# A change to a kernel

A Trainium2 kernel in Tile. Each change is traced through the code before it is run; then its result is given, and at the end why.

## The inputs

From the reference program:

~~~python
kernel_name = 'mk_adaln_attn_ffn_d1_seqx_r4_c226a1'
~~~

The reference program's inputs, by name, type and shape:

~~~text
x: float32 [8, 512, 256]
cond_1024: float32 [8, 256]
L0_cond_gate_w: float32 [768, 4]
L0_cond_gate_b: float32 [4]
L0_cond_time_w: float32 [256, 8]
L0_cond_time_b: float32 [8]
L0_cond_ew1: float32 [4, 256, 1024]
L0_cond_eb1: float32 [4, 1024]
L0_cond_ew2: float32 [4, 1024, 256]
L0_cond_eb2: float32 [4, 256]
L0_cond_sw1: float32 [256, 1024]
L0_cond_sb1: float32 [1024]
L0_cond_sw2: float32 [1024, 256]
L0_cond_sb2: float32 [256]
L0_attn_Wq: float32 [256, 512]
L0_attn_Wk: float32 [256, 512]
L0_attn_Wv: float32 [256, 512]
L0_attn_betas: float32 [1, 8, 1, 64]
L0_attn_Wo: float32 [512, 256]
L0_cond2_w_q: float32 [256, 256]
L0_cond2_b_q: float32 [256]
L0_cond2_w_k: float32 [256, 256]
L0_cond2_b_k: float32 [256]
L0_cond2_w_v: float32 [256, 256]
L0_cond2_b_v: float32 [256]
L0_cond2_w_o: float32 [256, 256]
L0_cond2_b_o: float32 [256]
L0_cond2_w_f1: float32 [256, 1024]
L0_cond2_b_f1: float32 [1024]
L0_cond2_w_f2: float32 [1024, 256]
L0_cond2_b_f2: float32 [256]
L0_cond2_w_ada: float32 [256, 1536]
L0_cond2_b_ada: float32 [1536]
L0_ffn_wqkv: float32 [2, 256, 1536]
L0_ffn_q_scale: float32 [2, 64]
L0_ffn_k_scale: float32 [2, 64]
L0_ffn_wo: float32 [2, 512, 256]
L0_ffn_ln_g: float32 [2, 256]
L0_ffn_ln_b: float32 [2, 256]
L0_ffn_w1: float32 [2, 256, 1364]
L0_ffn_b1: float32 [2, 1364]
L0_ffn_w2: float32 [2, 682, 256]
L0_ffn_b2: float32 [2, 256]
~~~

## The kernel

This version passes the check below. Parts that the changes do not touch are left out, as marked.

~~~python
import math
from contextlib import ExitStack
import numpy as np
import concourse.bass as bass
import concourse.tile as tile
from concourse import mybir
from concourse.masks import make_identity
from concourse._compat import with_exitstack
F32 = mybir.dt.float32
BF16 = mybir.dt.bfloat16
AF = mybir.ActivationFunctionType
ALU = mybir.AluOpType
AX = mybir.AxisListType
PSUM = bass.MemoryType.PSUM
P = 128
NB, SEQ, DIM = 8, 512, 256
NT = SEQ // P
NE, HID = 4, 1024
TOPK = 2
NFC = HID // P
HEAD, WRIST = SEQ // 3, 2 * (SEQ // 3)
AH, ADK, NSEG = 8, 64, 8
CH, CHD = 16, 16
LH, LDK = 8, 64
GHID = int(DIM * 4 * 2 / 3)
NGC = -(-GHID // P)
TAIL = GHID - (NGC - 1) * P
GATE_AT = 64
W1_COLS = 2 * (NGC - 1) * P + GATE_AT + TAIL
NEG = -1e30
BEGIN_AHEAD = 43
HEADS_AHEAD = 9
END_AT = 3
TILES_AHEAD = 3
PROJECT_AT = 7
SHIFT_BEATS = 4
def _beta(a, b):
    return math.exp(math.lgamma(a) + math.lgamma(b) - math.lgamma(a + b))
BETA_RATIO = _beta(CHD / 2, 0.5) / _beta(DIM / 2, 0.5)
EPS = 1e-7
MAX_TANH = float(np.float32(1.0 - 1e-5))
MAX_LEN = math.atanh(MAX_TANH)
E_ROW = 4 * HID + NFC
C_BF1 = 0
C_LAYER = C_BF1 + NFC
LAYER_COLS = 4 + 2 * NGC
N_COLS = C_LAYER + 2 * LAYER_COLS
class Core:
    def __init__(self, tc):
        self.tc, self.nc = tc, tc.nc
    def mm(self, out, lhsT, rhs, start=True, stop=True):
        self.nc.tensor.matmul(out, lhsT=lhsT, rhs=rhs, start=start, stop=stop)
    def tr(self, out, in_):
        n = in_.shape[0]
        self.nc.tensor.transpose(out, in_, self.ident[:n, :n])
HOLD, URGENT, BULK = "hold", "urgent", "bulk"
def pipeline(tasks):
    tasks, live, hold = iter(tasks), [], False
    while True:
        if not hold:
            live += [t for t in [next(tasks, None)] if t is not None]
        if not live:
            return
        said = [(t, next(t, StopIteration)) for t in live]
        live = [t for t, r in said if r is not StopIteration]
        hold = any(r is HOLD for _, r in said)
def persistent(k, pool):
    nc = k.nc
    k.X = pool.tile([P, NB * NT, DIM], F32, name="X")
    k.ident = pool.tile([P, P], F32, name="ident")
    k.ones = pool.tile([NB, P], F32, name="ones")
    k.mhalf = pool.tile([P, 1], F32, name="mhalf")
    make_identity(nc, k.ident)
    nc.vector.memset(k.ones, 1.0)
    nc.vector.memset(k.mhalf, -0.5)
    k.cols = pool.tile([P, N_COLS], F32, name="cols")
def load_x(k, A):
    for b in range(NB):
        eng = k.nc.sync if b % 2 == 0 else k.nc.scalar
        eng.dma_start(
            out=k.X[:, b * NT : (b + 1) * NT, :],
            in_=A["x"][b].rearrange("(t p) d -> p t d", p=P),
        )
def conditioning(k, A, gate):
    nc, tc = k.nc, k.tc
    k.pick = gate.tile([P, NB, TOPK, 4], F32, name="pick")
    k.erow = gate.tile([P, NB, TOPK], mybir.dt.int32, name="erow")
    k.w5T = gate.tile([NE + 1, NB], F32, name="w5T")
    with tc.tile_pool(name="c0", bufs=1, side="right") as p, tc.tile_pool(
        name="c0ps", bufs=1, space=PSUM
    ) as ps:
        cond = p.tile([NB, DIM], F32, name="cond")
        gsum = p.tile([P, NT, 3], F32, name="gsum")
        gw = p.tile([P, 3, 2, NE], F32, name="gw")
        tw = p.tile([P, 2, 2 * NE], F32, name="tw")
        rows = p.tile([1, 3 * NE + 6 * DIM], F32, name="rows0")
        wada = p.tile([P, 2, 6 * DIM], F32, name="wada")
        ada8 = p.tile([NB, 6 * DIM], F32, name="ada8")
        num = p.tile([P, NE + 1], F32, name="num")
# ... lines 100 to 110 left out
        sil = p.tile([NB, DIM], F32, name="sil")
        nc.scalar.activation(sil, cond, AF.Silu)
        cT_ps = ps.tile([P, 2, 2, NB], F32, name="cT_ps")
# ... lines 114 to 116 left out
        cT = p.tile([P, 2, 2, NB], F32, name="cT")
        nc.vector.tensor_copy(cT, cT_ps)
        for i in range(3):
            ada_ps = ps.tile([NB, 2 * DIM], F32, name="ada_ps", tag="ada", bufs=2)
# ... lines 121 to 129 left out
        agg_ps = ps.tile([P, 2, NB, 3], F32, name="agg_ps")
# ... lines 131 to 140 left out
        agg = p.tile([P, 2, 3, NB], F32, name="agg")
        nc.vector.tensor_copy(agg.rearrange("p c g b -> p c b g"), agg_ps)
        mod_ps = ps.tile([NB, 3 * NE], F32, name="mod_ps")
# ... lines 144 to 149 left out
        mod = p.tile([NB, 3 * NE], F32, name="mod")
        nc.vector.tensor_copy(mod, mod_ps)
        lg = p.tile([NB, NE], F32, name="lg")
# ... lines 153 to 156 left out
        st = p.tile([NB, 4], F32, name="st")
        nc.vector.tensor_reduce(st[:, 0:1], lg, AX.X, ALU.max, negate=True)
        sc = p.tile([NB, NE], F32, name="sc")
        nc.scalar.activation(sc, lg, AF.Exp, bias=st[:, 0:1])
# ... lines 161 to 163 left out
        rank = p.tile([NB, NE], F32, name="rank")
        beat = p.tile([NB, NE], F32, name="beat")
# ... lines 166 to 174 left out
        w5 = p.tile([NB, NE + 1], F32, name="w5")
# ... lines 176 to 182 left out
        wT_ps = ps.tile([NE + 1, NB], F32, name="wT_ps")
        k.tr(wT_ps, w5)
        nc.vector.tensor_copy(k.w5T, wT_ps)
        q = p.tile([NB, TOPK, 4], F32, name="q")
        for j in range(TOPK):
            w, e = q[:, j, 2:3], q[:, j, 3:4]
            nc.vector.tensor_scalar(beat, rank, float(j), None, ALU.is_equal)
            both = p.tile([NB, 2, NE], F32, name=f"both{j}")
# ... lines 191 to 197 left out
        diag = p.tile([NB, NB, TOPK * 4], F32, name="diag")
# ... lines 199 to 203 left out
        px_ps = ps.tile([P, NB, TOPK, 4], F32, name="px_ps")
# ... lines 205 to 211 left out
def mixture(k, A, wS, pw, eb2, mask5):
    nc, tc = k.nc, k.tc
    with tc.tile_pool(name="a", bufs=2, side="right") as p, tc.tile_pool(
        name="aps", bufs=1, space=PSUM
    ) as ps:
        ones = p.tile([P, SEQ], F32, name="ones_row", bufs=1)
        nc.gpsimd.memset(ones, 1.0)
        for b in range(NB):
            wR = []
            for j in range(TOPK):
                w = pw.tile([P, E_ROW], F32, tag="wR", name="wR", bufs=3)
# ... lines 223 to 229 left out
            wm = p.tile([P, TOPK, SEQ], F32, tag="wm", name="wm")
# ... lines 231 to 235 left out
            xT = p.tile([P, 2, SEQ], F32, tag="xT", name="xT")
            for kc in range(2):
                tp = ps.tile([P, SEQ], F32, tag="tp", name="tp", bufs=1)
# ... lines 239 to 244 left out
            py = [ps.tile([P, SEQ], F32, tag="py", name="py", bufs=4) for _ in range(2)]
            todo = []
            def second(j, fc, hT):
                w2 = (wS if j < 0 else wR[j])[:, 2 * HID : 4 * HID]
                w2 = w2.rearrange("p (f d) -> p f d", f=NFC)
                for oc in range(2):
                    k.mm(
                        py[oc],
                        w2[:, fc, oc * P : (oc + 1) * P],
                        hT,
                        j < 0 and fc == 0,
                        False,
                    )
            for j in range(-1, TOPK):
                w = wS if j < 0 else wR[j]
                w1 = w[:, : 2 * HID].rearrange("p (c f) -> p c f", c=2)
                for fc in range(NFC):
                    ph = ps.tile([P, SEQ], F32, tag="ph", name="ph", bufs=3)
                    hT = p.tile([P, SEQ], F32, tag="hT", name="hT", bufs=4)
# ... lines 264 to 275 left out
            m5 = p.tile([NE + 1, SEQ], F32, tag="m5", name="m5")
# ... lines 277 to 280 left out
def memory_attention(k, wB, betas):
# ... lines 282 to 286 left out
    np_ = AH // 2
    with tc.tile_pool(name="b", bufs=2) as p, tc.tile_pool(
        name="bps", bufs=2, space=PSUM
    ) as ps:
        gate = p.tile([P, 2, AH * ADK], F32, name="gate", bufs=1)
        nc.scalar.activation(gate[:, 0, :], betas, AF.Sigmoid)
        nc.vector.tensor_scalar(gate[:, 1, :], gate[:, 0, :], -1.0, 1.0, ALU.mult, ALU.add)
        vg = p.tile([P, NT, np_, 129], F32, name="vg", bufs=1)
        nc.vector.memset(vg[:, :, :, 64:65], 1.0)
        v1 = [p.tile([P, NT, AH, 65], F32, name=f"v1{i}", bufs=1) for i in range(2)]
        for i in range(2):
            nc.vector.memset(v1[i][:, :, :, 64:65], 1.0)
        pr = p.tile([P, AH, P], F32, name="pr", bufs=1)
        nc.gpsimd.memset(pr, 0.0)
        st = p.tile([P, NSEG, np_, 130], F32, name="st", bufs=1)
# ... lines 302 to 304 left out
        T = {}
        def big(name):
            return ps.tile([P, 1024], F32, tag="big", name=name, bufs=3)
        def small(name):
            return ps.tile([P, 512], F32, tag="small", name=name, bufs=2)
        def elu1(src, out):
            e = p.tile([P, SEQ], F32, tag="e", name="e")
            nc.scalar.activation(e, src, AF.Exp)
            nc.gpsimd.tensor_scalar_min(e, e, 1.0)
            nc.vector.scalar_tensor_tensor(out, src, 0.0, e, ALU.max, ALU.add)
        def project(b):
            qT = p.tile([P, np_, SEQ], F32, tag="qT", name="qT", bufs=1)
            kT = p.tile([P, np_, SEQ], F32, tag="kT", name="kT", bufs=1)
            sqT = p.tile([P, np_, SEQ], F32, tag="sqT", name="sqT", bufs=1)
            sk = p.tile([P, NT, AH * ADK], F32, tag="sk", name="sk", bufs=1)
            T[b] = qT, kT, sqT
            xT = k.ccT[:, b]
            todo = []
            def flip(pair, skT):
                tp = small("skt")
                for t in range(NT):
                    k.tr(tp[:, t * P : (t + 1) * P], skT[:, t * P : (t + 1) * P])
                nc.scalar.copy(
                    sk[:, :, pair * P : (pair + 1) * P], tp.rearrange("p (t f) -> p t f", t=NT)
                )
            for pair in range(np_):
                f = slice(pair * P, (pair + 1) * P)
                for w, dst in ((wk, kT), (wq, qT)):
# ... lines 333 to 335 left out
                    if w is wk:
                        skT = p.tile([P, SEQ], F32, tag="skT", name="skT")
# ... lines 338 to 377 left out
        def attend(b, t):
# ... lines 379 to 400 left out
            mx = p.tile([P, 2, np_], F32, tag="mx", name="mx")
            nc.vector.tensor_reduce(mx, sc, AX.X, ALU.max)
            sb = p.tile([P, 2, np_, 64], F32, tag="sb", name="sb")
# ... lines 404 to 410 left out
            rd = p.tile([P, np_, 2], F32, tag="rd", name="rd")
            nc.vector.reciprocal(rd, nd[:, :, 64:66])
            att = p.tile([P, np_, 2, 64], F32, tag="att", name="att", bufs=3)
# ... lines 414 to 421 left out
            prT = p.tile([P, AH, P], F32, tag="prTs", name="prTs", bufs=1)
# ... lines 423 to 430 left out
            rl = p.tile([P, AH], F32, tag="rl", name="rl")
            nc.vector.reciprocal(rl, dot[:, :, 64])
            d = p.tile([P, AH, 64], F32, tag="d", name="d")
# ... lines 434 to 440 left out
            attT = p.tile([P, 4, P], F32, tag="attTs", name="attTs")
# ... lines 442 to 451 left out
        def tasks():
            for b in range(NB):
                yield project(b)
                for t in range(NT):
                    yield attend(b, t)
        pipeline(tasks())
def rsqrt_steps(nc, x, y, t):
    bits = lambda a: a.bitcast(mybir.dt.int32)
    nc.vector.tensor_scalar(bits(y), bits(x), -0.5, float(0x5F3759DF), ALU.mult, ALU.add)
    for i in range(3):
        if i:
            yield
        nc.vector.tensor_mul(t, x, y)
        nc.vector.scalar_tensor_tensor(t, t, -0.5, y, ALU.mult, ALU.mult)
        nc.vector.scalar_tensor_tensor(y, t, 1.5, y, ALU.add, ALU.mult)
def rsqrt(nc, x, y, t):
    for _ in rsqrt_steps(nc, x, y, t):
        pass
def returned(gen):
    while True:
        try:
            next(gen)
        except StopIteration as end:
            yield end.value
            return
        yield None
class Norms:
    def __init__(self, k, pool, name):
        self.k, self.pool, self.name = k, pool, name
    def new(self, n, tag):
        bufs = 1 if n > 3 * NT and tag != "h2" else 2
        return self.pool.tile([P, n], F32, tag=f"{self.name}_{tag}{n}", name=tag, bufs=bufs)
    def inverse(self, n2, tag):
        nc, w = self.k.nc, n2.shape[1]
        c, r = self.new(w, f"{tag}c"), self.new(w, f"{tag}r")
        nc.vector.tensor_scalar_max(c, n2, EPS * EPS)
        if w <= NT:
            nc.gpsimd.tensor_tensor(r, c, self.k.mhalf.to_broadcast([P, w]), ALU.pow)
            yield
        else:
            yield from rsqrt_steps(nc, c, r, self.new(w, f"{tag}t"))
        return c, r
    def length(self, n2, tag):
        c, r = yield from self.inverse(n2, tag)
        n = self.new(n2.shape[1], f"{tag}n")
        self.k.nc.vector.tensor_mul(n, c, r)
        return n, r
    def shorten(self, n2, by=1.0, tag="sh"):
        _, r = yield from self.inverse(n2, tag)
        self.k.nc.vector.tensor_scalar(r, r, MAX_LEN * by, by, ALU.mult, ALU.min)
        return r
# ... lines 503 to 525 left out
def hyperbolic(k, wC, rows):
    nc, tc = k.nc, k.tc
    D = DIM
    wqkv = wC[:, : 6 * D].rearrange("p (c f) -> p c f", c=2)
    wo = wC[:, 6 * D : 8 * D].rearrange("p (c f) -> p c f", c=2)
    w1 = wC[:, 8 * D : 16 * D].rearrange("p (c f) -> p c f", c=2)
    w2 = wC[:, 16 * D :].rearrange("p (c f) -> p c f", c=NFC)
    b_qkv, b_o, b_f2 = rows[:, : 3 * D], rows[:, 3 * D : 4 * D], rows[:, 4 * D :]
    nq = CH // 4
    with tc.tile_pool(name="c", bufs=1, side="right") as p, tc.tile_pool(
        name="csm", bufs=2, side="right"
    ) as sm, tc.tile_pool(name="cps", bufs=1, space=PSUM) as ps:
        qk_tok = [p.tile([P, 2, NT, 4, 32], F32, name=f"qk_tok{i}") for i in range(2)]
        v_aug = [p.tile([P, NT, 4, 32], F32, name=f"v_aug{i}") for i in range(4)]
# ... lines 540 to 544 left out
        ones = p.tile([P, 1], F32, name="ones_col")
        nc.gpsimd.memset(ones, 1.0)
        S, Q = {}, {}
        norms = {n: Norms(k, sm, n) for n in ("b", "m", "e0", "e1")}
        def bank(name):
            return ps.tile([P, 512], F32, tag="bank", name=name, bufs=7)
        def ada_rows(b, lo, n, tag):
            out = p.tile([P, n, D], F32, tag=tag, name=tag)
            nc.sync.dma_start(
                out=out.rearrange("p n d -> p (n d)"),
                in_=k.ada[b : b + 1, lo * D : (lo + n) * D].to_broadcast([P, n * D]),
            )
            return out
        def square_sum(src, out):
            junk = p.tile([P, D], F32, tag="junk", name="junk")
            nc.scalar.activation(junk, src, AF.Square, accum_out=out)
        def dot(a, b, out):
            junk = p.tile([P, D], F32, tag="junkv", name="junkv")
            nc.vector.scalar_tensor_tensor(
                junk, a, 1.0, b, ALU.mult, ALU.mult, accum_out=out
            )
        def modulated(nm, xs, sh, sc, v):
# ... lines 567 to 575 left out
            x2 = sm.tile([P, NT], F32, tag=f"{nm.name}_x2", name="x2", bufs=4)
# ... lines 577 to 605 left out
        def flip(src):
            out = p.tile([P, 2, SEQ], F32, tag="vT", name="vT", bufs=2)
            for kc in range(2):
                tp = bank("flip")
                for t in range(NT):
                    k.tr(tp[:, t * P : (t + 1) * P], src[:, t, kc * P : (kc + 1) * P])
                yield URGENT
                nc.vector.tensor_copy(out[:, kc, :], tp)
            return out
        def sums(xs, u, gate, acc, evict, ready):
            u2, a2, xa = acc
            made, left = {}, [NT]
            def rest():
                for t in range(NT + 1):
                    while t < NT and t not in made:
# ... lines 621 to 631 left out
            for t in range(NT):
                while not ready(t):
                    yield URGENT
                out = p.tile([P, D], F32, tag="u1", name="u1", bufs=3)
# ... lines 636 to 675 left out
        def tiles(b):
            return [k.X[:, b * NT + t, :] for t in range(NT)]
        def begin(b):
            nm = norms["b"]
            rows = ada_rows(b, 0, 2, "ada_a")
            v = p.tile([P, NT, D], F32, tag="v_b", name="v")
# ... lines 682 to 684 left out
            u = p.tile([P, NT, 3 * D], F32, tag="u_b", name="u", bufs=2)
# ... lines 686 to 688 left out
            for i in range(len(halves) + 4):
# ... lines 690 to 696 left out
                if i >= 3 and i % 2 and i // 2 - 1 < NT:
                    t = i // 2 - 1
                    sq[t] = p.tile([P, 3 * D], F32, tag="sq", name="sq")
# ... lines 700 to 724 left out
        def heads(g):
# ... lines 726 to 742 left out
            for i in range(3):
                if i:
                    dst = p.tile([P, SEQ], F32, tag="qk"[i - 1] + "T", name="qkT", bufs=2)
# ... lines 746 to 755 left out
        def attention():
            pend = []
            def values(g, jt, pts, oT):
                for h in range(4):
                    k.mm(
                        oT[32 * h : 32 * h + 32, :],
                        v_aug[g % 4][:, jt, h, :],
                        pts[h // 2][:, h % 2, :],
                        jt == 0,
                        jt == NT - 1,
                    )
                if jt == NT - 1:
                    start(finish(g, oT))
            def finish(g, oT):
                yield URGENT
                oS = p.tile([P, SEQ], F32, tag="oS", name="oS", bufs=2)
# ... lines 772 to 779 left out
                rl = sm.tile([P, NT, 4], F32, tag="rl", name="rl")
                nc.vector.reciprocal(rl, tp[:, :, :, CHD])
                if a == 0:
                    S[b]["o"] = p.tile([P, NT, D], F32, tag="o", name="o", bufs=2)
# ... lines 784 to 791 left out
            for g in range(NB * nq):
                qT, kT = Q.pop(g)
                oT = ps.tile([P, SEQ], F32, tag="oT", name="oT")
                for jt in range(NT):
# ... lines 796 to 801 left out
                    for h in range(4):
                        if h % 2 == 0:
                            pts.append(p.tile([P, 2, SEQ], F32, tag="pt", name="pt", bufs=4))
# ... lines 805 to 814 left out
        def middle(b):
# ... lines 816 to 818 left out
            for t in range(NT + 1):
# ... lines 820 to 825 left out
                if t < NT:
                    sq = p.tile([P, D], F32, tag="sqm", name="sqm")
# ... lines 828 to 847 left out
            def project():
                for t in range(NT):
                    pps[t] = bank("wo")[:, :D]
                    for kc in range(2):
                        k.mm(pps[t], oT[:, kc, t * P : (t + 1) * P], wo[:, kc, :], kc == 0, kc == 1)
                    yield
            def evict(t, out):
                nc.vector.tensor_add(out, pps[t], b_o)
# ... lines 856 to 861 left out
            yield from joined(nm, xs, x2, o, acc)
            waiting.append(b)
        def end(b):
            nm, xs = norms[f"e{b % 2}"], tiles(b)
            rows = ada_rows(b, 3, 2, "ada_e")
            v = p.tile([P, NT, D], F32, tag="v_e", name="v", bufs=2)
# ... lines 868 to 873 left out
            uT = p.tile([P, NFC, SEQ], F32, tag="uT", name="uT")
            sq = p.tile([P, SEQ], F32, tag="sqs", name="sqs")
            pps, sqs, f2, made, summed = {}, {}, {}, [], []
            acc = [nm.new(NT, f"j_{i}") for i in ("u2", "a2", "xa")]
            def f1():
                for fc in range(NFC + 1):
                    if fc:
                        i = fc - 1
                        bias = k.cols[:, C_BF1 + i : C_BF1 + i + 1]
                        nc.vector.tensor_scalar(uT[:, i, :], pps.pop(i), bias, None, ALU.add)
                        made.append(i)
                    if fc < NFC:
                        pp = pps[fc] = bank("f1")
                        for kc in range(2):
                            k.mm(pp, w1[:, kc, fc * P : (fc + 1) * P], vT[:, kc, :], kc == 0, kc == 1)
                    yield URGENT
            def squares():
                for i in range(NFC + 1):
                    while i < NFC and i not in made:
                        yield BULK
                    yield BULK
                    if i > 1:
                        nc.gpsimd.tensor_add(sq, sq, sqs.pop(i - 1))
                    if i < NFC:
                        if i:
                            sqs[i] = p.tile([P, SEQ], F32, tag="sq1", name="sq1", bufs=2)
                        nc.scalar.activation(sqs[i] if i else sq, uT[:, i, :], AF.Square)
                summed.append(True)
            def project():
                for t in range(NT):
                    pp = bank("f2")[:, :D]
                    for fc in range(NFC):
                        k.mm(
                            pp, uT[:, fc, t * P : (t + 1) * P], w2[:, fc, :], fc == 0, fc == NFC - 1
                        )
                        if fc == NFC // 2 - 1:
                            yield
                    f2[t] = pp
                    yield
# ... lines 913 to 928 left out
            def evict(t, out):
                nc.vector.scalar_tensor_tensor(
                    out, f2[t], f[:, t : t + 1], b_f2, ALU.mult, ALU.add
                )
# ... lines 933 to 936 left out
        n = 8 * nq
        live, waiting = [], []
        def start(f):
            live.append([f, None])
        def advance():
            for s in sorted(live, key=lambda s: (URGENT, None, BULK).index(s[1])):
                s[1] = next(s[0], HOLD)
            live[:] = [s for s in live if s[1] is not HOLD]
        steps = attention()
        for i in range(-BEGIN_AHEAD, NB * n + 2):
# ... lines 947 to 950 left out
            if (i + HEADS_AHEAD) % 8 == 0 and 0 <= i + HEADS_AHEAD < NB * n:
                start(heads((i + HEADS_AHEAD) // 8))
            if waiting and (i % n == END_AT or i > (NB - 1) * n):
                start(end(waiting.pop(0)))
            advance()
        while live or waiting:
            if waiting:
                start(end(waiting.pop(0)))
            advance()
class Beats:
    def __init__(self):
        self.live = []
    def start(self, f):
        self.live.append([f, None])
    def advance(self):
        for s in sorted(self.live, key=lambda s: (URGENT, None, BULK).index(s[1])):
            s[1] = next(s[0], HOLD)
        self.live[:] = [s for s in self.live if s[1] is not HOLD]
def windowed(k, A, out):
    nc, tc = k.nc, k.tc
    np_ = LH // 2
    I, D = LH * LDK, DIM
    nt = 2 * NB * NT
    beats = Beats()
    with tc.tile_pool(name="d", bufs=1) as p, tc.tile_pool(
        name="dsm", bufs=2
    ) as sm, tc.tile_pool(name="dps", bufs=1, space=PSUM) as ps:
        win32 = p.tile([P, 2 * P], F32, tag="scl", name="win32")
        nc.gpsimd.dma_start(out=win32, in_=A["cst_win"])
        win = p.tile([P, 2, 2 * P], BF16, name="win")
        identb = p.tile([P, P], BF16, name="identb")
        for i in range(2):
            nc.vector.tensor_copy(win[:, i, :], win32)
        nc.vector.tensor_copy(identb, k.ident)
        W, S = {}, {}
        def bank(name):
            return ps.tile([P, 512], F32, tag="bank", name=name, bufs=8)
        def load_attention(l):
            wqkv = p.tile([P, 2, 3 * I], F32, tag="wqkv", name="wqkv", bufs=2)
            nc.sync.dma_start(out=wqkv, in_=A["w_qkv"][l].rearrange("p (c f) -> p c f", c=2))
            wo = p.tile([P, 4, D], F32, tag="wo", name="wo", bufs=2)
            nc.scalar.dma_start(
                out=wo, in_=A["w_d"][l][:, : 4 * D].rearrange("p (c f) -> p c f", c=4)
            )
            rot = p.tile([P, NT, 4 * LDK], F32, tag="rot", name="rot", bufs=2)
            nc.gpsimd.dma_start(out=rot, in_=A["cst_rot"].rearrange("p t a b d -> p t (a b d)"))
            scl = p.tile([P, 4 * LDK], F32, tag="scl", name="scl")
            nc.gpsimd.dma_start(out=scl, in_=A["qk_scale"][l].to_broadcast([P, 4 * LDK]))
            for t in range(NT):
                nc.gpsimd.tensor_mul(rot[:, t, :], rot[:, t, :], scl)
            W["qkv", l], W["wo", l] = wqkv, wo
            W["rot", l] = rot.rearrange("p t (a b d) -> p t a b d", a=2, b=2)
        def load_ffn(l):
            w1 = p.tile([P, 2, W1_COLS], F32, tag="w1", name="w1")
            w2 = p.tile([P, NGC, D], F32, tag="w2", name="w2w")
            m = 4 * D + 2 * W1_COLS
            nc.sync.dma_start(
                out=w1, in_=A["w_d"][l][:, 4 * D : m].rearrange("p (c f) -> p c f", c=2)
            )
            nc.scalar.dma_start(
                out=w2, in_=A["w_d"][l][:, m:].rearrange("p (c f) -> p c f", c=NGC)
            )
            b2 = p.tile([P, D], F32, tag="b2", name="b2")
            nc.gpsimd.dma_start(out=b2, in_=A["rows_d"][l].to_broadcast([P, D]))
            W["w1", l], W["w2", l], W["b2", l] = w1, w2, b2
        def project(m):
            n, t = divmod(m, NT)
            l, b = divmod(n, NB)
            if t == 0 and b == 0:
                load_attention(l)
            wqkv, rot = W["qkv", l], W["rot", l]
            if t == 0:
                hT = p.tile([P, 2, SEQ + 2], F32, tag="hT", name="hT", bufs=2)
                nc.gpsimd.memset(hT[:, 1, 0:1], 0.0)
                S["hT"] = hT
                S["kT", n] = p.tile([P, np_, SEQ], F32, tag="kT", name="kT", bufs=2)
# ... lines 1027 to 1033 left out
            def project_to(i):
                o = bank("qkv"[i])
                for kc in range(2):
                    k.mm(
                        o,
                        hT[:, kc, 1 - kc + t * P : 1 - kc + (t + 1) * P],
                        wqkv[:, kc, i * I : (i + 1) * I],
                        kc == 0,
                        kc == 1,
                    )
                return o
            def tmp(name):
                return p.tile([P, 2 * I], F32, tag="tmp", name=name, bufs=3)
# ... lines 1047 to 1051 left out
            qk = p.tile([P, 2 * I], F32, tag="qk", name="qk")
# ... lines 1053 to 1064 left out
            v = S["v", m] = p.tile([P, I], F32, tag="v", name="v", bufs=5)
# ... lines 1066 to 1074 left out
            ss = sm.tile([P, 2 * LH], F32, tag="ss", name="ss")
            nc.vector.reduce_sum(ss, sq.rearrange("p (h d) -> p h d", d=LDK), AX.X)
            nc.vector.tensor_scalar_max(ss, ss, 1e-24)
            rn = S["rn", m] = sm.tile([P, 2 * LH], F32, tag="rn", name="rn", bufs=4)
            yield
            for _ in rsqrt_steps(nc, ss, rn, sm.tile([P, 2 * LH], F32, tag="rt", name="rt")):
# ... lines 1081 to 1089 left out
            qT = S["qT", m] = p.tile([P, np_, P], F32, tag="qT", name="qT", bufs=3)
# ... lines 1091 to 1094 left out
            yield URGENT
            nc.scalar.copy(qT, tps[0])
            nc.vector.tensor_copy(kT[:, :, t * P : (t + 1) * P], tps[1])
        def attend(m):
            n, t = divmod(m, NT)
            l, b = divmod(n, NB)
            qT, kT, rn, wo = S.pop(("qT", m)), S["kT", n], S.pop(("rn", m)), W["wo", l]
            nw = 2 if t else 1
            j0 = (t + 1 - nw) * P
            sums = sm.tile([P, np_, 2], F32, tag="sums", name="sums")
            nmx = sm.tile([P, np_, 2], F32, tag="nmx", name="nmx")
            def scores(half):
                sc = [
                    bank("sc").rearrange("p (a j) -> p a j", a=2)[:, :, : nw * P]
                    for _ in range(2)
                ]
                for h in range(2):
                    k.mm(sc[h], identb, win[:, :, (2 - nw) * P :], True, False)
                for a in range(2):
                    for h in range(2):
                        r = slice(64 * h, 64 * h + 64)
                        k.mm(
                            sc[h][:, a, :],
                            qT[r, 2 * half + a, :],
                            kT[r, 2 * half + a, j0 : (t + 1) * P],
                            False,
                            a == 1,
                        )
                return sc
            def exponents(half, sc):
                pairs = slice(2 * half, 2 * half + 2)
                for h in range(2):
                    nc.vector.tensor_reduce(nmx[:, pairs, h], sc[h], AX.X, ALU.max, negate=True)
                nc.vector.tensor_mul(
                    nmx[:, pairs, :],
                    nmx[:, pairs, :],
                    rn[:, 4 * half : 4 * half + 4].rearrange("p (a h) -> p a h", a=2),
                )
                yield URGENT
                pr = p.tile([P, 2, 2, nw * P], F32, tag="pr", name="pr", bufs=3)
                prs.append(pr)
                for h in range(2):
                    for a in range(2):
                        i = 4 * half + 2 * a + h
                        nc.scalar.activation(
                            pr[:, a, h, :],
                            sc[h][:, a, :],
                            AF.Exp,
                            bias=nmx[:, 2 * half + a, h : h + 1],
                            scale=rn[:, i : i + 1],
                            accum_out=sums[:, 2 * half + a, h : h + 1],
                        )
            def normalise(half):
                s = sums[:, 2 * half : 2 * half + 2]
                nc.vector.reciprocal(s, s)
                nc.gpsimd.tensor_mul(
                    prs[half], prs[half], s.unsqueeze(3).to_broadcast([P, 2, 2, nw * P])
                )
            prs = []
            sc = scores(0)
            yield URGENT
            yield from exponents(0, sc)
            sc = scores(1)
            yield URGENT
            yield from exponents(1, sc)
# ... lines 1160 to 1164 left out
            prT = p.tile([P, LH * nw, P], F32, tag="prT", name="prT")
            for half in range(2):
                flat = prs[half].rearrange("p a h j -> p (a h j)")
                tps = [bank("prT").rearrange("p (c i) -> p c i", c=4) for _ in range(nw)]
                for i in range(nw):
                    for c in range(4):
                        j = 4 * i + c
                        k.tr(tps[i][:, c, :], flat[:, j * P : (j + 1) * P])
                yield URGENT
                for i in range(nw):
                    dst = prT[:, 4 * (half * nw + i) : 4 * (half * nw + i + 1)]
                    if (half * nw + i) % 2:
                        nc.scalar.copy(dst, tps[i])
                    else:
                        nc.vector.tensor_copy(dst, tps[i])
            yield
            po = bank("o").rearrange("p (c t) -> p c t", c=np_)
            for pair in range(np_):
                for w in range(nw):
                    for i in range(2):
                        h = 2 * pair + i
                        k.mm(
                            po[64 * i : 64 * i + 64, pair, :],
                            S["v", m + 1 - nw + w][:, h * LDK : (h + 1) * LDK],
                            prT[:, h * nw + w, :],
                            w == 0,
                            w == nw - 1,
                        )
            yield URGENT
            oT = p.tile([P, np_, P], F32, tag="oT", name="oT")
# ... lines 1195 to 1202 left out
            if t == 0:
                h = S["h", n] = p.tile([P, NT, D], F32, tag="h", name="h", bufs=2)
                nc.vector.memset(h[0:1, 0, P:], 0.0)
                S["bn", n] = sm.tile([P, NT, 2, 6], F32, tag="bn", name="bn")
                S["mv", n] = sm.tile([P, NT, 2], F32, tag="mv", name="mv")
# ... lines 1208 to 1217 left out
            if t == NT - 1:
                beats.start(ffn(n))
        def ffn(n):
            l, b = divmod(n, NB)
            if b == 0:
                load_ffn(l)
            col = C_LAYER + l * LAYER_COLS
            cols = lambda i, r=slice(0, P): k.cols[r, col + i : col + i + 1]
            y = k.X[:, b * NT : (b + 1) * NT, :]
            h, mv = S.pop(("h", n)), S.pop(("mv", n))
            x1 = []
            def load_x1(t):
                x1.append(p.tile([P, D], F32, tag="x1", name="x1", bufs=2))
                nc.gpsimd.dma_start(out=x1[t], in_=k.x1[b, t * P : (t + 1) * P, :])
            if l == 1:
                load_x1(0)
                load_x1(1)
            rs = sm.tile([P, 2, NT], F32, tag="rs", name="rs")
# ... lines 1236 to 1247 left out
            hT = p.tile([P, 2, SEQ], F32, tag="hnT", name="hnT")
            for kc in range(2):
                tp = bank("hnTp")
                for t in range(NT):
                    k.tr(tp[:, t * P : (t + 1) * P], h[:, t, kc * P : (kc + 1) * P])
                yield URGENT
                nc.vector.tensor_scalar(
                    hT[:, kc, :], tp, cols(kc), cols(2 + kc), ALU.mult, ALU.add
                )
            yield
            w1, w2, b2 = W["w1", l], W["w2", l], W["b2", l]
            g = p.tile([P, NGC, SEQ], F32, tag="g", name="g")
            def gated(pa, gl, c, r):
                nc.vector.scalar_tensor_tensor(
                    g[r, c, :], pa, cols(4 + c, r), gl[r], ALU.add, ALU.mult
                )
            def gelu(pg, c, rows, grows):
                gl = p.tile([P, SEQ], F32, tag="gl", name="gl", bufs=2)
                nc.scalar.activation(
                    gl[:rows], pg, AF.Gelu, bias=cols(4 + NGC + c, grows)
                )
                return gl
            def hidden(name, lo, cols):
                pp = bank(name)[:cols]
                for kc in range(2):
                    k.mm(pp, w1[:, kc, lo : lo + cols], hT[:, kc, :], kc == 0, kc == 1)
                return pp
            for c in range(NGC - 1):
                pg = hidden("g", (NGC - 1 + c) * P, P)
                yield URGENT
                gl = gelu(pg, c, P, slice(0, P))
                pa = hidden("a", c * P, P)
                yield URGENT
                gated(pa, gl, c, slice(0, P))
            gr = slice(GATE_AT, GATE_AT + TAIL)
            pp = hidden("agt", 2 * (NGC - 1) * P, gr.stop)
            yield URGENT
            gl = gelu(pp[gr], NGC - 1, TAIL, gr)
            yield URGENT
            gated(pp[:TAIL], gl, NGC - 1, slice(0, TAIL))
            for t in range(NT):
                yield
                pp = bank("w2")[:, :D]
                for c in range(NGC):
                    r = slice(0, P if c < NGC - 1 else TAIL)
                    k.mm(
                        pp, g[r, c, t * P : (t + 1) * P], w2[r, c, :], c == 0, c == NGC - 1
                    )
                    if c == NGC // 2 - 1:
                        yield
                yield URGENT
                nc.vector.tensor_add(y[:, t, :], y[:, t, :], pp)
                nc.gpsimd.tensor_add(y[:, t, :], y[:, t, :], b2)
                if l == 1:
                    nc.gpsimd.tensor_add(y[:, t, :], y[:, t, :], x1[t])
                    if t + 2 < NT:
                        load_x1(t + 2)
                    eng = nc.sync if t % 2 else nc.scalar
                    eng.dma_start(out=out[b, t * P : (t + 1) * P, :], in_=y[:, t, :])
        i = -8 * TILES_AHEAD
        while i < 8 * nt or beats.live:
            m, r = divmod(i, 8)
            if r == 0 and 0 <= m < nt:
                beats.start(attend(m))
            if r == PROJECT_AT and m + TILES_AHEAD < nt:
                beats.start(project(m + TILES_AHEAD))
            beats.advance()
            i += 1
@with_exitstack
def stack_kernel(ctx: ExitStack, tc: tile.TileContext, A, out: bass.AP):
    nc = tc.nc
    k = Core(tc)
    dram = ctx.enter_context(tc.tile_pool(name="dram", bufs=1, space=bass.MemoryType.DRAM))
    k.ada = dram.tile([NB, 6 * DIM], F32, name="ada")
    k.x1 = dram.tile([NB, SEQ, DIM], F32, name="x1d")
    persistent(k, ctx.enter_context(tc.tile_pool(name="keep", bufs=1)))
    load_x(k, A)
    with tc.tile_pool(name="gate", bufs=1) as gate, tc.tile_pool(name="cc", bufs=1) as cc:
        k.ccT = cc.tile([P, NB, 2, SEQ], F32, name="ccT")
        with tc.tile_pool(name="wb", bufs=1) as pb:
            with tc.tile_pool(name="wa", bufs=1, side="right") as pa:
                wS = pa.tile([P, E_ROW], F32, name="wS")
                eb2 = pa.tile([NE + 1, DIM], F32, name="eb2")
                mask5 = pa.tile([NE + 1, SEQ], F32, name="mask5")
# ... lines 1332 to 1337 left out
                wB = pb.tile([P, 4096], F32, name="wB")
                betas = pb.tile([P, AH * ADK], F32, name="betas")
# ... lines 1340 to 1343 left out
    with tc.tile_pool(name="wc", bufs=1) as pc:
        wC = pc.tile([P, 24 * DIM], F32, name="wC")
        rows = pc.tile([P, 5 * DIM], F32, name="rows_c")
# ... lines 1347 to 1355 left out
def _rows(w):
    r, n = w.shape
    c = -(-r // P)
    out = np.zeros((c * P, n), w.dtype)
    out[:r] = w
    return out.reshape(c, P, n).transpose(1, 0, 2).reshape(P, c * n)
def _col(v):
    return _rows(v[:, None])
def _shape_constants():
# ... lines 1365 to 1375 left out
    c["cst_num"] = np.concatenate(
        [np.tile(np.arange(NE), (P, 1)), np.arange(P)[:, None]], 1
    )
    half = np.arange(0, LDK, 2, dtype=np.float64)
    t = tok.astype(np.float64)[:, None]
    fr = t / 10000.0 ** (half / LDK)
    sc = ((half + 0.4 * LDK) / (1.4 * LDK)) ** ((t - SEQ // 2) / (P // 2))
# ... lines 1383 to 1420 left out
    def gate(w):
        a, g, m = w[:, :GHID], w[:, GHID:], GHID - TAIL
        fill = np.zeros((len(w), GATE_AT - TAIL), w.dtype)
        return np.concatenate([a[:, :m], g[:, :m], a[:, m:], fill, g[:, m:]], 1)
# ... lines 1425 to 1435 left out
    half = lambda v: np.concatenate([v[LDK // 2 :], v[: LDK // 2]])
# ... lines 1437 to 1452 left out
def kernel(**inputs):
# ... lines 1454 to 1457 left out
    for n, a in _pack({n: np.asarray(v) for n, v in inputs.items()}).items():
        arrays[f"in_{n}_dram"] = a
        A[n] = nc.dram_tensor(
            f"in_{n}_dram", a.shape, mybir.dt.from_np(a.dtype), kind="ExternalInput"
        ).ap()
    out = nc.dram_tensor("out_0_dram", (NB, SEQ, DIM), F32, kind="ExternalOutput").ap()
# ... lines 1464 to 1468 left out
~~~

## The check

Each version is built for the chip and then run in the instruction-level simulator with its race detector on. The run must end, and the outputs must be finite and agree with the reference within bounds. A version can fail by a data race, a semaphore race, a deadlock, NaN or inf, wrong values, a read of memory that it has not written, or a refusal by the build. The simulator fills memory that was never written with NaN and refuses most reads of bytes that still belong to an earlier tile. Tile gives a tile its slot at its first write; tiles of one tag take their slots in the order in which the code first writes them, while other ready work may be reordered; a deadlock over slots is found when the kernel is built.

## Change 1, to the kernel above

~~~diff
--- before.py
+++ after.py
@@ -32,7 +32,8 @@
 HEADS_AHEAD = 9
 END_AT = 3
 TILES_AHEAD = 3
-PROJECT_AT = 7
+PROJECT_AT = 6
+FULL_BEATS = (0,)
 SHIFT_BEATS = 4
 def _beta(a, b):
     return math.exp(math.lgamma(a) + math.lgamma(b) - math.lgamma(a + b))
@@ -959,13 +960,17 @@
             advance()
 class Beats:
     def __init__(self):
-        self.live = []
-    def start(self, f):
-        self.live.append([f, None])
+        self.live, self.now = [], 0
+    def start(self, f, first=None):
+        self.live.append([f, first])
     def advance(self):
         for s in sorted(self.live, key=lambda s: (URGENT, None, BULK).index(s[1])):
             s[1] = next(s[0], HOLD)
         self.live[:] = [s for s in self.live if s[1] is not HOLD]
+        self.now += 1
+    def until(self, *rest):
+        while self.now % 8 in rest:
+            yield
 def windowed(k, A, out):
     nc, tc = k.nc, k.tc
     np_ = LH // 2
@@ -983,6 +988,8 @@
             nc.vector.tensor_copy(win[:, i, :], win32)
         nc.vector.tensor_copy(identb, k.ident)
         W, S = {}, {}
+        g = p.tile([P, NGC, SEQ], F32, name="g")
+        nc.gpsimd.memset(g[:, NGC - 1, :], 0.0)
         def bank(name):
             return ps.tile([P, 512], F32, tag="bank", name=name, bufs=8)
         def load_attention(l):
@@ -1000,19 +1007,20 @@
                 nc.gpsimd.tensor_mul(rot[:, t, :], rot[:, t, :], scl)
             W["qkv", l], W["wo", l] = wqkv, wo
             W["rot", l] = rot.rearrange("p t (a b d) -> p t a b d", a=2, b=2)
-        def load_ffn(l):
-            w1 = p.tile([P, 2, W1_COLS], F32, tag="w1", name="w1")
-            w2 = p.tile([P, NGC, D], F32, tag="w2", name="w2w")
+        def load_w1(l):
             m = 4 * D + 2 * W1_COLS
+            w1 = W["w1", l] = p.tile([P, 2, W1_COLS], F32, tag="w1", name="w1")
             nc.sync.dma_start(
                 out=w1, in_=A["w_d"][l][:, 4 * D : m].rearrange("p (c f) -> p c f", c=2)
             )
-            nc.scalar.dma_start(
+        def load_w2(l):
+            m = 4 * D + 2 * W1_COLS
+            w2 = W["w2", l] = p.tile([P, NGC, D], F32, tag="w2", name="w2w")
+            nc.sync.dma_start(
                 out=w2, in_=A["w_d"][l][:, m:].rearrange("p (c f) -> p c f", c=NGC)
             )
-            b2 = p.tile([P, D], F32, tag="b2", name="b2")
+            b2 = W["b2", l] = p.tile([P, D], F32, tag="b2", name="b2")
             nc.gpsimd.dma_start(out=b2, in_=A["rows_d"][l].to_broadcast([P, D]))
-            W["w1", l], W["w2", l], W["b2", l] = w1, w2, b2
         def project(m):
             n, t = divmod(m, NT)
             l, b = divmod(n, NB)
@@ -1103,34 +1111,34 @@
             j0 = (t + 1 - nw) * P
             sums = sm.tile([P, np_, 2], F32, tag="sums", name="sums")
             nmx = sm.tile([P, np_, 2], F32, tag="nmx", name="nmx")
-            def scores(half):
-                sc = [
-                    bank("sc").rearrange("p (a j) -> p a j", a=2)[:, :, : nw * P]
-                    for _ in range(2)
-                ]
+            sc = [
+                bank("sc").rearrange("p (a j) -> p a j", a=2)[:, :, : nw * P] for _ in range(4)
+            ]
+            for s in sc:
+                k.mm(s, identb, win[:, :, (2 - nw) * P :], True, False)
+            for pair in range(np_):
                 for h in range(2):
-                    k.mm(sc[h], identb, win[:, :, (2 - nw) * P :], True, False)
-                for a in range(2):
-                    for h in range(2):
-                        r = slice(64 * h, 64 * h + 64)
-                        k.mm(
-                            sc[h][:, a, :],
-                            qT[r, 2 * half + a, :],
-                            kT[r, 2 * half + a, j0 : (t + 1) * P],
-                            False,
-                            a == 1,
-                        )
-                return sc
-            def exponents(half, sc):
-                pairs = slice(2 * half, 2 * half + 2)
-                for h in range(2):
-                    nc.vector.tensor_reduce(nmx[:, pairs, h], sc[h], AX.X, ALU.max, negate=True)
-                nc.vector.tensor_mul(
-                    nmx[:, pairs, :],
-                    nmx[:, pairs, :],
-                    rn[:, 4 * half : 4 * half + 4].rearrange("p (a h) -> p a h", a=2),
-                )
-                yield URGENT
+                    r = slice(64 * h, 64 * h + 64)
+                    k.mm(
+                        sc[pair // 2 * 2 + h][:, pair % 2, :],
+                        qT[r, pair, :],
+                        kT[r, pair, j0 : (t + 1) * P],
+                        False,
+                        pair % 2 == 1,
+                    )
+            yield URGENT
+            for i, s in enumerate(sc):
+                pairs = slice(i // 2 * 2, i // 2 * 2 + 2)
+                nc.vector.tensor_reduce(nmx[:, pairs, i % 2], s, AX.X, ALU.max, negate=True)
+                if i % 2:
+                    nc.vector.tensor_mul(
+                        nmx[:, pairs, :],
+                        nmx[:, pairs, :],
+                        rn[:, 2 * i - 2 : 2 * i + 2].rearrange("p (a h) -> p a h", a=2),
+                    )
+            yield URGENT
+            prs = []
+            def exponents(half):
                 pr = p.tile([P, 2, 2, nw * P], F32, tag="pr", name="pr", bufs=3)
                 prs.append(pr)
                 for h in range(2):
@@ -1138,7 +1146,7 @@
                         i = 4 * half + 2 * a + h
                         nc.scalar.activation(
                             pr[:, a, h, :],
-                            sc[h][:, a, :],
+                            sc[2 * half + h][:, a, :],
                             AF.Exp,
                             bias=nmx[:, 2 * half + a, h : h + 1],
                             scale=rn[:, i : i + 1],
@@ -1150,13 +1158,9 @@
                 nc.gpsimd.tensor_mul(
                     prs[half], prs[half], s.unsqueeze(3).to_broadcast([P, 2, 2, nw * P])
                 )
-            prs = []
-            sc = scores(0)
+            exponents(0)
             yield URGENT
-            yield from exponents(0, sc)
-            sc = scores(1)
-            yield URGENT
-            yield from exponents(1, sc)
+            exponents(1)
             normalise(0)
             yield
             normalise(1)
@@ -1177,7 +1181,7 @@
                         nc.scalar.copy(dst, tps[i])
                     else:
                         nc.vector.tensor_copy(dst, tps[i])
-            yield
+            yield BULK
             po = bank("o").rearrange("p (c t) -> p c t", c=np_)
             for pair in range(np_):
                 for w in range(nw):
@@ -1219,8 +1223,9 @@
                 beats.start(ffn(n))
         def ffn(n):
             l, b = divmod(n, NB)
-            if b == 0:
-                load_ffn(l)
+            if n == 0:
+                load_w1(0)
+                load_w2(0)
             col = C_LAYER + l * LAYER_COLS
             cols = lambda i, r=slice(0, P): k.cols[r, col + i : col + i + 1]
             y = k.X[:, b * NT : (b + 1) * NT, :]
@@ -1245,6 +1250,7 @@
                     )
                 if t % 2:
                     yield
+            yield
             hT = p.tile([P, 2, SEQ], F32, tag="hnT", name="hnT")
             for kc in range(2):
                 tp = bank("hnTp")
@@ -1255,8 +1261,7 @@
                     hT[:, kc, :], tp, cols(kc), cols(2 + kc), ALU.mult, ALU.add
                 )
             yield
-            w1, w2, b2 = W["w1", l], W["w2", l], W["b2", l]
-            g = p.tile([P, NGC, SEQ], F32, tag="g", name="g")
+            w1 = W["w1", l]
             def gated(pa, gl, c, r):
                 nc.vector.scalar_tensor_tensor(
                     g[r, c, :], pa, cols(4 + c, r), gl[r], ALU.add, ALU.mult
@@ -1272,31 +1277,39 @@
                 for kc in range(2):
                     k.mm(pp, w1[:, kc, lo : lo + cols], hT[:, kc, :], kc == 0, kc == 1)
                 return pp
+            free = lambda: beats.until(*FULL_BEATS)
             for c in range(NGC - 1):
+                yield from free()
                 pg = hidden("g", (NGC - 1 + c) * P, P)
                 yield URGENT
                 gl = gelu(pg, c, P, slice(0, P))
+                yield from free()
                 pa = hidden("a", c * P, P)
                 yield URGENT
                 gated(pa, gl, c, slice(0, P))
             gr = slice(GATE_AT, GATE_AT + TAIL)
+            yield from free()
             pp = hidden("agt", 2 * (NGC - 1) * P, gr.stop)
             yield URGENT
             gl = gelu(pp[gr], NGC - 1, TAIL, gr)
+            if n == NB - 1:
+                load_w1(1)
             yield URGENT
             gated(pp[:TAIL], gl, NGC - 1, slice(0, TAIL))
+            w2, b2 = W["w2", l], W["b2", l]
             for t in range(NT):
-                yield
+                yield from free()
                 pp = bank("w2")[:, :D]
                 for c in range(NGC):
-                    r = slice(0, P if c < NGC - 1 else TAIL)
                     k.mm(
-                        pp, g[r, c, t * P : (t + 1) * P], w2[r, c, :], c == 0, c == NGC - 1
+                        pp, g[:, c, t * P : (t + 1) * P], w2[:, c, :], c == 0, c == NGC - 1
                     )
                     if c == NGC // 2 - 1:
                         yield
+                        yield from free()
                 yield URGENT
                 nc.vector.tensor_add(y[:, t, :], y[:, t, :], pp)
+                yield BULK
                 nc.gpsimd.tensor_add(y[:, t, :], y[:, t, :], b2)
                 if l == 1:
                     nc.gpsimd.tensor_add(y[:, t, :], y[:, t, :], x1[t])
@@ -1304,11 +1317,13 @@
                         load_x1(t + 2)
                     eng = nc.sync if t % 2 else nc.scalar
                     eng.dma_start(out=out[b, t * P : (t + 1) * P, :], in_=y[:, t, :])
+            if n == NB - 1:
+                load_w2(1)
         i = -8 * TILES_AHEAD
         while i < 8 * nt or beats.live:
             m, r = divmod(i, 8)
             if r == 0 and 0 <= m < nt:
-                beats.start(attend(m))
+                beats.start(attend(m), BULK)
             if r == PROJECT_AT and m + TILES_AHEAD < nt:
                 beats.start(project(m + TILES_AHEAD))
             beats.advance()
~~~

### Trace

1. Hunks in order.
 - Constants: `PROJECT_AT` 7 to 6, new `FULL_BEATS = (0,)`.
 - `Beats`: counter `now`, start priority `first`, generator `until`.
 - `windowed`: one `g` [P, 6, 512] for the whole pool, with a memset of chunk 5.
 - `load_ffn` is split into `load_w1` and `load_w2`; the w2 DMA moves to sync.
 - `attend`: four `sc` banks opened at once (tag "bank", bufs=8), then all reduces, then the exponents; `po` waits behind a BULK yield.
 - `ffn`: new load places, one extra yield, `until` before each bank, full-height w2 matmuls, a BULK yield before the Pool adds.
 - Main loop: `attend` starts as BULK.

2. Beat counter. `i` starts at -24 with `now` 0, and both rise by one per pass, so `now % 8` equals `r` during each `advance`. `until(0)` yields once when r is 0; on the next beat r is 1 and it leaves. The sort key accepts `first=BULK` and `None`. A generator started from inside `advance` is appended to `live` while a sorted copy is walked, so it first runs on the next beat. After `i` reaches 8*nt, `advance` still increments `now`, so no `until` spins for ever.

3. Scores. Does each bank get the right heads? For pairs 0 to 3 and h 0 to 1 the bank is `sc[pair // 2 * 2 + h]`: pair 0 gives banks 0 and 1, pair 1 the same two at column block 1, pairs 2 and 3 give banks 2 and 3. Every bank first takes `k.mm(s, identb, ..., True, False)` over all its used columns, which overwrites and sets the bits; both later matmuls have start False and add. No second start lands in any of these banks. The PSUM page warns of two row tiles writing one bank together. Bank index parity is h, and rows are `64 * h`, so the two head matmuls of a bank use the same row tile; the full-height mask matmul that precedes them is the one the old `scores` also issued first, and the TensorE page states that matmuls complete in program order.

4. Reduces and exponents. For i=0..3, `nmx[:, pairs, i % 2]` covers pairs 0:2 then 2:4. At i=1 the product uses `rn[:, 0:4]`, at i=3 `rn[:, 4:8]`, matching `4 * half`. `exponents` reads `sc[2 * half + h][:, a, :]` with bias `nmx[:, 2 * half + a, h]`, both written a beat earlier. It holds no yield any more and is called plainly; `prs = []` precedes it. The loop name `s` in `attend` does not touch the local `s` of `normalise`. The values agree with the old ones.

5. Do slots of `attend` and `project` close a cycle? Exponents now run at offsets 2 and 3 rather than 2 and 4, and all later steps come one beat sooner. `pr` (bufs=3): half 1 of tile m waits for half 0 of tile m-1, that is for its transposes; both moved one beat earlier, so their distance is the same. `project` also starts one beat earlier, so `v` (bufs=5) against the `po` reads keeps its distance, except that `po` is BULK within its beat. Even at an equal beat the blocked `v` write is no input of the older `po`, so that matmul remains ready work. `qT` (bufs=3): tile m is now wholly read at beat 8m, before `project(m+3)` starts at 8m+6. `qT`, `rn` and `kT` for tile m+3 have 18 beats before `attend(m+3)` reads them, one more than before.

6. Banks. Can four score banks jam eight slots? The `rest` of the `project` and `attend` lines is left out, so the live total cannot be formed. What matters is whether a holder depends on a later bank. Banks 0 and 1 are freed by reduces and exponents of half 0, 2 and 3 by half 1; neither needs a new bank beyond `pr` slots, which need transposes of earlier tiles. Those take at most two banks at a time and are freed by plain copies. A w2 bank that is half filled at the mid yield needs only further matmuls, which take no new bank. By these dependences a blocked first write waits on work that needs no further bank of its own. No cycle shows in the printed lines, but this is the least closed count.

7. Shared `g`. Formerly each `ffn` had its own tile; now correctness rests on the emission order: are all g reads of `ffn(n)` traced before the first g write of `ffn(n+1)`? Attend starts are 32 beats apart per batch, and 32 is a multiple of 8, so every `ffn` begins 32 beats after the last, at the same phase. Taking the printed yields of `ffn`: two in the statistics loop, one new, two for `hT`, one after. The first `pg` is at offset 6, the first `gated` at 8, `pa` of c=4 at 15, "agt" at 16, tail `gated` and first w2 half at 18, then three beats per t: second halves at 19, 22, 25, 28. `until` adds at most one beat per eight, about four in all. The last read is near 32; the next first write is at 40 or later. Yields hidden before the first bank shift both alike. The order holds, and Tile's access history supplies the WAR waits.

8. Full-height matmul. `GHID` = 682, `NGC` = 6, `TAIL` = 42. Partitions 42 to 127 of chunk 5 are zeroed by `nc.gpsimd.memset(g[:, NGC - 1, :], 0.0)` and `gated` writes only `slice(0, TAIL)` there, so they stay zero in every batch. On the other operand, the DMA fills all of `w2` [P, 6, 256], padding included. `_pack` is left out; `_rows` pads with `np.zeros`, so the products are 0*0. The operands match: 128 partitions each, starting at 0. `g` had a tag in this pool before, so space does not grow.

9. Weights. `load_w1(0)` and `load_w2(0)` run at n=0 before use. `load_w1(1)` is traced in `ffn(7)` after its last `hidden`; `ffn(8)` reads `W["w1", 1]` more than 20 beats later. `load_w2(1)` is traced at the end of `ffn(7)`, offset about 30 to 34. The lookup `w2, b2 = W["w2", l], W["b2", l]` was moved after the tail, so `ffn(8)` does it at offset 50 or later: no KeyError. With one slot each, the loads wait for the layer 0 readers, all traced earlier. `b2` likewise follows the last Pool add of `ffn(7)`.

10. x1. `ffn(n)` may now end at 34, past the start of `ffn(n+1)` at 32, which calls `load_x1(0)` and `load_x1(1)` with bufs=2. The second needs the slot of x1[3], whose Pool add may be traced two beats later, also on Pool. Does the DMA block that add? A tile gets its slot at its first write, and the add is ready work that depends on w2 matmuls and an x1[3] loaded earlier, not on the new tile. It may be placed first, so no cycle closes.

11. Weighing. No certain fault was found. The riskiest new access is the shared `g`, closed by the 32-beat spacing of `ffn` starts against a last read near 32 and a first write at 8 of the next. The remaining doubt is slot ordering, bank or x1, where part of the code is unseen. The forecast is a pass.

Verdict before the run: it passes the check (chance of passing: 80 in 100).

### Result

The version deadlocked.

~~~text
DeadlockException: Deadlock detected!
Tile x1_21082 (needed by I-21083, InstDMACopy from kernel.py::1236) is waiting for a slot of tag 'x1' (without tag= or offset=, a tile's tag is its name) of pool 'd' (bufs=2); all of that tag's slots are held by x1_20955, x1_21080.
If the tiles on a line above must be live at the same time, raise bufs= for their tag or give some of them another tag.
  line 1479, in kernel: with tile.TileContext(nc) as tc:
~~~

## Trying a fix

The DMA of `load_x1` waits to fill `x1_21082`; `x1_20955` and `x1_21080` hold both slots. Two loads open each layer 1 `ffn`, so the waiter is likely its `x1[1]`, `x1_21080` its `x1[0]`, and `x1_20955` the older `x1[3]`. By step 7's offsets that tile's Pool add falls at 30, plus up to about four beats from `until`; the next `ffn` starts at 32. The load is then traced before the add that frees its slot. Step 10 saw this order, but wrongly trusted the add to be placed first. The beats that `until` adds set it off. A repair must trace both loads behind that add. Beside the `w2, b2` lookup this costs no space, unlike a third buffer; the loads there still precede their readers.

~~~diff
--- before.py
+++ after.py
@@ -1235,7 +1235,4 @@
                 x1.append(p.tile([P, D], F32, tag="x1", name="x1", bufs=2))
                 nc.gpsimd.dma_start(out=x1[t], in_=k.x1[b, t * P : (t + 1) * P, :])
-            if l == 1:
-                load_x1(0)
-                load_x1(1)
             rs = sm.tile([P, 2, NT], F32, tag="rs", name="rs")
             nc.vector.tensor_scalar_add(rs[:, 0, :], mv[:, :, 1], 1e-5)
@@ -1298,4 +1295,7 @@
             gated(pp[:TAIL], gl, NGC - 1, slice(0, TAIL))
             w2, b2 = W["w2", l], W["b2", l]
+            if l == 1:
+                load_x1(0)
+                load_x1(1)
             for t in range(NT):
                 yield from free()
~~~

The loads of the next `ffn` now come at offset 18 or later, beat 50 or more after the older start, while the older `x1[3]` is added by about 34. Each later load follows the add of its predecessor in the slot. No tile grows. The deadlock may have hidden a second one, most likely over the eight `bank` slots, whose count rests partly on left-out lines; but layer 0 runs the same pattern and the message names only `x1`. Chance of passing: 85 in 100.

The patched version passed the check.

The pass confirms that tracing both layer 1 loads behind the older batch's last `x1` read removes the deadlock; that no bank deadlock was hidden behind it holds for this build. The patch was not run on a chip. It cures the fault and keeps the whole change, but gives up the early prefetch: both loads are now traced after the hidden layer instead of before it. The words "A repair must trace both loads behind that add" ask for too much: `x1_21080`, the first load's tile, already held a slot, so only the second load had to come behind the add.

## Why change 1 failed

Under `tc.manual_schedule()`, in which `windowed` is traced, a first write that waits for a slot cannot be overtaken by a later read on the same engine that frees it; the message, read with the code, shows this for two operations on the Pool queue. Before the change the last Pool adds of `ffn` sat at offset 29, ahead of the next start at 32, if the left-out lines of `ffn` hold no further yield. Now at least two `until` waits fall in every batch, so they come at 32 or later, and `None` sorts before `BULK`.

On a chip. The build stops while the instructions are being ordered, so no program exists and nothing reaches a chip.

The trace in hindsight. Step 10 already had the order of the two instructions, then wrote "It may be placed first, so no cycle closes." That assumed, unchecked, that ready work overtakes a DMA waiting for a slot on its own engine. Counting the version before the change would have shown that the adds used to precede the loads, so that nothing there relied on such reordering.

Step 11 then left x1 as a mere doubt and called `g` the riskiest access; in the patched version `g` is unchanged and passes. Step 9 also miscounted: by the printed yields `ffn(8)` looks up `W["w1", 1]` 19 or 20 beats after `load_w1(1)`, not "more than 20", but nothing hangs on it. Step 4's "both written a beat earlier" is wrong too: the scores are written at offset 0 and `nmx` at 1, while the exponents run at 2 and 3; the order still holds. Step 1's "`until` before each bank" leaves out that the two `hnTp` banks have none.

To carry over. When a change alters the yields or the priorities of a generator that overlaps its next instance, recount its last read of every tag with few slots against the next instance's first write. If, under `tc.manual_schedule()`, the waiting write is now traced before the read that frees its slot, and that read is on the same engine or needs work traced behind the write there, do not count on reordering to save it.
